# A change to a kernel

A Trainium2 kernel in raw Bass. Each change is traced through the code before it is run; then its result is given, and at the end why.

## The inputs

The reference program's inputs, by name, type and shape:

~~~text
x: float32 [64, 64, 512]
cond_1024: float32 [64, 256]
L0_cond_W3: float32 [256, 512]
L0_cond_b3: float32 [512]
L0_cond_W2: float32 [512, 512]
L0_cond_b2: float32 [512]
L0_ffn_W_base: float32 [512, 512]
L0_ffn_b_base: float32 [512]
L0_ffn_A_s: float32 [512, 16]
L0_ffn_B_s: float32 [16, 512]
L0_ffn_A_r: float32 [6, 512, 16]
L0_ffn_B_r: float32 [6, 16, 512]
L0_ffn_W_router: float32 [512, 6]
L0_ffn_b_router: float32 [6]
~~~

## The kernel

This version passes the check below. Parts that the changes do not touch are left out, as marked.

~~~python
import concourse.bass as bass
from concourse import mybir
from contextlib import ExitStack
def adaln_ffn(nc, x, cond, W3, b3, W2, b2, W_base, b_base, A_s, B_s, A_r, B_r, W_router, b_router, out):
    F32 = mybir.dt.float32
    F32R = mybir.dt.float32r
    ALU = mybir.AluOpType
    ACT = mybir.ActivationFunctionType
    AX = mybir.AxisListType
    P = 128
    B, N, D = x.shape
    Q = cond.shape[1]
    E, _, R = A_r.shape
    KC = D // P
    QC = Q // P
    TG = 512
    TT = TG // P
    BG = TG // N
    NG = B * N // TG
    S = 32
    NQ = P // S
    ONE = E
    SH = 16
    RO = 32
    WARM_LOAD, WARM_W3 = 9, 4
    assert ONE < SH and SH + R <= RO and RO + E * R == P and TT == KC and NG % 2 == 0 and NG >= 4
    x_groups = x.rearrange("b n d -> (b n) d").rearrange("(g t p) d -> g p t d", t=TT, p=P)
    x_quarters = x.rearrange("b n d -> (b n) d").rearrange("(g b i) (q f) -> g q i b f", b=TG // S, i=S, q=NQ)
    out_groups = out.rearrange("b n d -> (b n) d").rearrange("(g t p) d -> g p t d", t=TT, p=P)
    ctx = ExitStack()
    with ctx:
        def sb(name, shape, dt=F32):
            return ctx.enter_context(nc.sbuf_tensor(name, shape, dt))
        def bank(name):
            return ctx.enter_context(nc.psum_tensor(name, [P, 512], F32))
        def sem(name):
            return ctx.enter_context(nc.semaphore(name))
        edge = sb("edge", [P, 480])
        x_nat = [sb(f"x_nat{i}", [P, TT, D]) for i in range(2)]
        x_quart = [sb(f"x_quart{i}", [P, TG // S, KC * S]) for i in range(2)]
        xT = [sb(f"xT{i}", [P, TG]) for i in range(2)]
        out_nat = [sb(f"out_nat{i}", [P, TT, D]) for i in range(2)]
        x1_sum = sb("x1_sum", [P, KC, TG])
        x1_full = sb("x1_full", [P, KC, TG])
        x1_hi = [sb(f"x1_hi{i}", [P, KC, TG], F32R) for i in range(2)]
        x1_lo = [sb(f"x1_lo{i}", [P, KC, TG], F32R) for i in range(2)]
        y_hi = sb("y_hi", [P, KC, TG], F32R)
        y_lo = sb("y_lo", [P, KC, TG], F32R)
        h_sb = sb("h_sb", [P, TG])
        hw_full = sb("hw_full", [P, TG])
        hw_hi = sb("hw_hi", [P, TG], F32R)
        hw_lo = sb("hw_lo", [P, TG], F32R)
        W2_f = sb("W2_f", [P, KC, D])
        Wb_f = sb("Wb_f", [P, KC, D])
        Wd_f = sb("Wd_f", [P, KC, P])
        Wu_f = sb("Wu_f", [P, D])
        W2_hi = sb("W2_hi", [P, KC, D], F32R)
        W2_lo = sb("W2_lo", [P, KC, D], F32R)
        Wb_hi = sb("Wb_hi", [P, KC, D], F32R)
        Wb_lo = sb("Wb_lo", [P, KC, D], F32R)
# ... lines 61 to 68 left out
        vsum_head = sb("vsum_head", [P, KC, BG])
# ... lines 70 to 73 left out
        W3_sb = sb("W3_sb", [P, QC, D])
        cond_sb = sb("cond_sb", [B, Q])
        condT = sb("condT", [P, QC, B])
        qT = sb("qT", [P, KC, B])
        b3_sb = sb("b3_sb", [P, KC])
        b2_sb = sb("b2_sb", [P, KC])
        h_bias = sb("h_bias", [P, 1])
        ident = sb("ident", [P, P])
        earlier = sb("earlier", [P, E, E])
# ... lines 83 to 91 left out
        rden = sb("rden", [P, TT])
        w_full = sb("w_full", [P, TT, E])
        w_nat = sb("w_nat", [P, TT, S])
        w_pack = sb("w_pack", [P, TT, S], F32R)
        wT = sb("wT", [P, P])
        pick_one = sb("pick_one", [S, P])
        m2_ps = [bank(f"m2_ps{t}") for t in range(TT)]
        m1_ps = [bank(f"m1_ps{m}") for m in range(KC - 1)] + [m2_ps[2]]
        hT = bank("hT")
        q_ps = m1_ps
        head_ps = [m2_ps[0], m2_ps[1], m2_ps[3], hT]
        x_loaded = [sem(f"x_loaded{i}") for i in range(2)]
        head_loaded = [sem(f"head_loaded{t}") for t in range(TT)]
        head_turned = sem("head_turned")
        quart_loaded = [sem(f"quart_loaded{i}") for i in range(2)]
        stored = [sem(f"stored{i}") for i in range(2)]
        cond_loaded, W3_loaded, b3_loaded, b2_loaded = sem("cond_loaded"), sem("W3_loaded"), sem("b3_loaded"), sem("b2_loaded")
        W2_loaded = [sem(f"W2_loaded{c}") for c in range(KC)]
        Wb_loaded, Wd_loaded, Wu_loaded = sem("Wb_loaded"), sem("Wd_loaded"), sem("Wu_loaded")
        bias_loaded = sem("bias_loaded")
        idle_ready = sem("idle_ready")
        zeroed, ident_ready, const_ready = sem("zeroed"), sem("ident_ready"), sem("const_ready")
        bias_ready = sem("bias_ready")
        condT_done, condT_copied, q_done, qT_ready = sem("condT_done"), sem("condT_copied"), sem("q_done"), sem("qT_ready")
        W2_hi_ready, Wb_hi_ready, Wd_hi_ready, Wu_hi_ready = sem("W2_hi_ready"), sem("Wb_hi_ready"), sem("Wd_hi_ready"), sem("Wu_hi_ready")
        W2_lo_ready, Wb_lo_ready, Wd_lo_ready, Wu_lo_ready = sem("W2_lo_ready"), sem("Wb_lo_ready"), sem("Wd_lo_ready"), sem("Wu_lo_ready")
        vsum_head_ready = sem("vsum_head_ready")
        xT_ready, vsum_ready, x1_sum_ready, x1_full_ready = sem("xT_ready"), sem("vsum_ready"), sem("x1_sum_ready"), sem("x1_full_ready")
        x1_hi_ready, x1_lo_ready = sem("x1_hi_ready"), sem("x1_lo_ready")
        m1_done, y_full_ready, y_hi_ready, y_lo_ready = sem("m1_done"), sem("y_full_ready"), sem("y_hi_ready"), sem("y_lo_ready")
        h_done, h_ready = sem("h_done"), sem("h_ready")
# ... lines 123 to 128 left out
        GATE_STEPS = 9
        UP_TILES = (2, 0, 1, 3)
        block = ctx.enter_context(nc.Block())
        def per_batch(ap):
            return ap.rearrange("p (b n) -> p b n", n=N)
        def nth(g, par, unit):
            return (g + par) * (unit // 2)
        def turned(g, c):
            return KC * (g - 1) + c + 1
        def steps(eng, step):
            for g in range(3):
                step(g, g % 2)
            with eng.Fori(0, (NG - 4) // 2) as pair:
                for half in range(2):
                    step(pair * 2 + (3 + half), (3 + half) % 2)
            step(NG - 1, (NG - 1) % 2)
        def place(g):
            return tuple(isinstance(g, int) and g == n for n in (0, 1, NG - 1))
        def load_A_r(eng, chunks):
            for k in chunks:
                eng.dma_start(Wd_f[:, k, RO:P].rearrange("p (e r) -> p e r", r=R),
                              A_r[:, k * P:(k + 1) * P, :].rearrange("e p r -> p e r")).then_inc(Wd_loaded, 16)
        @block.sync
        def _(sp):
            def at(groups, g):
                if isinstance(g, int):
                    return groups[g]
                view = groups[bass.ds(g, 1)]
                return view.rearrange("a p t d -> (a p) t d") if len(view.shape) == 4 else \
                    view.rearrange("a q p t d -> (a q) p t d")
            def load_quarters(g, par):
                quarters = at(x_quarters, g)
                for q in range(NQ):
                    sp.dma_start(x_quart[par][q * S:(q + 1) * S, :, :], quarters[q]).then_inc(quart_loaded[par], 16)
            for t in range(TT):
                sp.dma_start(x_nat[0][:, t, :], x_groups[0][:, t, :]).then_inc(head_loaded[t], 16)
            sp.dma_start(W3_sb[:, :, :], W3.rearrange("(k p) d -> p k d", p=P)).then_inc(W3_loaded, 16)
            for c in range(KC):
                sp.dma_start(W2_f[:, c, :], W2.rearrange("(p c) n -> p c n", c=KC)[:, c, :]).then_inc(W2_loaded[c], 16)
            sp.dma_start(Wb_f[:, :, :], W_base.rearrange("(k p) d -> p k d", p=P)).then_inc(Wb_loaded, 16)
            sp.wait_ge(zeroed, 3)
            sp.dma_start(Wd_f[:, :, 0:E], W_router.rearrange("(k p) e -> p k e", p=P)).then_inc(Wd_loaded, 16)
            sp.dma_start(Wd_f[:, :, SH:SH + R], A_s.rearrange("(k p) r -> p k r", p=P)).then_inc(Wd_loaded, 16)
            load_A_r(sp, range(KC // 2, KC))
            load_quarters(1, 1)
            sp.dma_start(b2_sb[:, :], b2.rearrange("(k p) -> p k", p=P), allow_slow_non_contiguous=True).then_inc(b2_loaded, 16)
            sp.wait_ge(zeroed, 4)
            sp.dma_start(Wu_f[ONE:ONE + 1, :], b_base.rearrange("(a d) -> a d", a=1)).then_inc(Wu_loaded, 16)
            sp.dma_start(Wu_f[SH:SH + R, :], B_s).then_inc(Wu_loaded, 16)
            sp.dma_start(Wu_f[RO:P, :], B_r.rearrange("e r d -> (e r) d")).then_inc(Wu_loaded, 16)
            def store(g, par, added=(2, 3, 3, 4)):
                for t in range(TT):
                    sp.wait_ge(out_ready, TT * g + added[t])
                    sp.dma_start(at(out_groups, g)[:, t, :], out_nat[par][:, t, :]).then_inc(stored[par], 16)
            def step(g, par, first=False):
                if not (isinstance(g, int) and g + 2 >= NG):
                    if not first:
                        sp.wait_ge(xT_ready, turned(g, KC - 1))
                    load_quarters(g + 2, par)
                if not first:
                    store(g - 1, 1 - par)
                if not (isinstance(g, int) and g + 1 >= NG):
                    sp.dma_start(x_nat[1 - par][:, :, :], at(x_groups, g + 1)).then_inc(x_loaded[1 - par], 16)
                    sp.wait_ge(wT_ready, g + 1)
                    for q in range(NQ):
                        spread = wT[q * S:q * S + E, :].unsqueeze(1).to_broadcast([E, R, P])
                        sp.dma_start(gatesT[RO:P, q * P:(q + 1) * P], spread).then_inc(gates_spread, 16)
            step(0, 0, first=True)
            with sp.Fori(0, (NG - 4) // 2) as pair:
                for half in range(2):
                    step(pair * 2 + (1 + half), (1 + half) % 2)
            for g in range(NG - 3, NG):
                step(g, g % 2)
            store(NG - 1, (NG - 1) % 2, (1, 2, 3, 4))
            for par in range(2):
                sp.wait_ge(stored[par], 16 * TT * (NG // 2))
        @block.gpsimd
        def _(pool):
            nc.gpsimd.memset(ident[:, :], 0.0).then_inc(zeroed, 1)
            nc.gpsimd.memset(earlier[:, :, :], 1.0).then_inc(zeroed, 1)
            nc.gpsimd.memset(Wd_f[:, :, :], 0.0).then_inc(zeroed, 1)
            nc.gpsimd.memset(Wu_f[:, :], 0.0).then_inc(zeroed, 1)
            pool.wait_ge(zeroed, 2)
            nc.gpsimd.affine_select(out=ident[:, :], in_=ident[:, :], compare_op=ALU.not_equal, fill=1.0,
                                    base=0, pattern=[[-1, P]], channel_multiplier=1).then_inc(ident_ready, 1)
            nc.gpsimd.affine_select(out=earlier[:, :, :], in_=earlier[:, :, :], compare_op=ALU.is_gt, fill=0.0,
                                    base=0, pattern=[[1, E], [-1, E]], channel_multiplier=0).then_inc(const_ready, 1)
            nc.gpsimd.memset(w_pack[:, :, :].bitcast(F32), 0.0).then_inc(pick_step, 1)
            nc.gpsimd.memset(pick_one[:, :], 0.0).then_inc(pick_step, 1)
            nc.gpsimd.memset(w_nat[:, :, :], 0.0).then_inc(const_ready, 1)
            nc.gpsimd.memset(gatesT[0:RO, :], 1.0).then_inc(const_ready, 1)
            nc.gpsimd.memset(w_quads[:, :].bitcast(F32), 0.0).then_inc(const_ready, 1)
            pool.wait_ge(pick_step, 2)
            nc.gpsimd.memset(w_pack[:, :, 2 * E:2 * E + 1].bitcast(F32), 1.0).then_inc(const_ready, 1)
            experts = pick_one[:, RO:P].rearrange("p (e r) -> p e r", r=R)
            nc.gpsimd.affine_select(out=experts, in_=experts, compare_op=ALU.not_equal, fill=1.0,
                                    base=0, pattern=[[-1, E], [0, R]], channel_multiplier=1).then_inc(pick_step, 1)
            nc.gpsimd.affine_select(out=pick_one[:, 0:RO], in_=pick_one[:, 0:RO], compare_op=ALU.not_equal, fill=1.0,
                                    base=-2 * E, pattern=[[0, RO]], channel_multiplier=1).then_inc(pick_step, 1)
            pool.wait_ge(pick_step, 4)
            nc.gpsimd.affine_select(out=experts, in_=experts, compare_op=ALU.not_equal, fill=1.0,
                                    base=-E, pattern=[[-1, E], [0, R]], channel_multiplier=1).then_inc(pick_step, 1)
            def scale(g, c):
                n = KC * g + c
                pool.wait_ge(x1_sum_ready, n + 1)
                pool.wait_ge(x1_lo_ready, n + 1 - KC)
                nc.gpsimd.tensor_tensor(per_batch(x1_full[:, c, :]), per_batch(x1_sum[:, c, :]),
                                        qT[:, c, bass.ds(BG * g, BG)].unsqueeze(2).to_broadcast([P, BG, N]),
                                        ALU.mult).then_inc(x1_full_ready, 1)
            def W_rest(lo, full, hi, ready):
                nc.gpsimd.tensor_tensor(lo, full, hi.bitcast(F32), ALU.subtract).then_inc(ready, 1)
            for c in range(KC):
                pool.wait_ge(W2_hi_ready, c + 1)
                W_rest(W2_lo[:, c, :], W2_f[:, c, :], W2_hi[:, c, :], W2_lo_ready)
            pool.wait_ge(Wd_hi_ready, 1)
            W_rest(Wd_lo[:, :, :], Wd_f[:, :, :], Wd_hi[:, :, :], Wd_lo_ready)
            for k in range(KC):
                pool.wait_ge(Wb_hi_ready, k + 1)
                W_rest(Wb_lo[:, k, :], Wb_f[:, k, :], Wb_hi[:, k, :], Wb_lo_ready)
            scale(1, 0)
            scale(1, 1)
            pool.wait_ge(Wu_hi_ready, 1)
            W_rest(Wu_lo[:, :], Wu_f[:, :], Wu_hi[:, :], Wu_lo_ready)
            for c in range(2, KC):
                scale(1, c)
            with pool.Fori(2, NG) as g:
                for c in range(KC):
                    scale(g, c)
        @block.scalar
        def _(act):
            act.dma_start(cond_sb[:, :], cond).then_inc(cond_loaded, 16)
            act.dma_start(b3_sb[:, :], b3.rearrange("(p c) -> p c", c=KC)).then_inc(b3_loaded, 16)
            act.wait_ge(ident_ready, 1)
            nc.scalar.activation(h_bias[:, :], ident[:, ONE:ONE + 1], ACT.Copy).then_inc(bias_ready, 1)
            act.wait_ge(bias_ready, 1)
            act.dma_start(h_bias[0:E, :], b_router.rearrange("(e a) -> e a", a=1)).then_inc(bias_loaded, 16)
            def x1_split(g, par, c):
                act.wait_ge(x1_full_ready, KC * g + c + 1)
                nc.scalar.activation(x1_hi[par][:, c, :], x1_full[:, c, :], ACT.Copy).then_inc(x1_hi_ready, 1)
            def relu(g, m, first):
                n = KC * g + m
                act.wait_ge(m1_done, n + 1)
                nc.scalar.activation(y_hi[:, m, :], m1_ps[m][:, :], ACT.Relu,
                                     bias=b2_sb[:, m:m + 1]).then_inc(y_hi_ready, 1)
                nc.scalar.activation(m1_ps[m][:, :], m1_ps[m][:, :], ACT.Relu,
                                     bias=b2_sb[:, m:m + 1]).then_inc(y_full_ready, 1)
            act.wait_ge(condT_done, 1)
            nc.scalar.activation(condT[:, :, :], m1_ps[0][:, 0:QC * B].rearrange("p (k b) -> p k b", b=B), ACT.Copy).then_inc(condT_copied, 1)
            act.wait_ge(zeroed, 3)
            load_A_r(act, range(KC // 2))
            act.wait_ge(b3_loaded, 16)
            def q_relu(c):
                act.wait_ge(q_done, c + 1)
                nc.scalar.activation(qT[:, c, :], q_ps[c][:, 0:B], ACT.Relu,
                                     bias=b3_sb[:, c:c + 1]).then_inc(qT_ready, 1)
            def W2_split(c):
                act.wait_ge(W2_loaded[c], 16)
                nc.scalar.activation(W2_hi[:, c, :], W2_f[:, c, :], ACT.Copy).then_inc(W2_hi_ready, 1)
            def x1_split_head(c):
                act.wait_ge(x1_full_ready, c + 1)
                nc.scalar.activation(x1_hi[0][:, c, :], head_ps[c][:, :], ACT.Copy).then_inc(x1_hi_ready, 1)
            q_relu(0)
            W2_split(0)
            q_relu(1)
            x1_split_head(0)
            q_relu(2)
            x1_split_head(1)
            q_relu(3)
            W2_split(1)
            W2_split(2)
            x1_split_head(2)
            W2_split(3)
            act.wait_ge(Wd_loaded, 16 * (2 + KC))
            nc.scalar.activation(Wd_hi[:, :, :], Wd_f[:, :, :], ACT.Copy).then_inc(Wd_hi_ready, 1)
            x1_split_head(3)
            act.wait_ge(Wb_loaded, 16)
            for k in range(KC):
                nc.scalar.activation(Wb_hi[:, k, :], Wb_f[:, k, :], ACT.Copy).then_inc(Wb_hi_ready, 1)
            act.wait_ge(b2_loaded, 16)
            act.wait_ge(bias_loaded, 16)
            def pick_round():
                act.wait_ge(pick_step, 5)
                for q in range(NQ):
                    nc.scalar.activation(pick[q * S:(q + 1) * S, :], pick_one[:, :], ACT.Copy).then_inc(pick_ready, 1)
            def w_spread(g):
                act.wait_ge(wT_ready, NG)
                for q in range(NQ):
                    nc.scalar.activation(w_quads[q * S:(q + 1) * S, q * P:(q + 1) * P], wT[q * S:(q + 1) * S, :],
                                         ACT.Copy).then_inc(w_quads_ready, 1)
            def hw_split(toks, n):
                act.wait_ge(hw_ready, n)
                nc.scalar.activation(hw_hi[:, toks], hw_full[:, toks], ACT.Copy).then_inc(hw_hi_ready, 1)
            act.wait_ge(const_ready, 5)
            def step(g, par):
                first, second, last = place(g)
                def split(c):
                    if not last:
                        x1_split(g + 1, 1 - par, c)
                for m in range(KC):
                    relu(g, m, first)
                    if m == 0 and not first:
                        hw_split(slice(0, TG), g)
                    if not first and m >= (2 if second else 1):
                        split(m - (2 if second else 1))
                if first:
                    act.wait_ge(Wu_loaded, 48)
                    nc.scalar.activation(Wu_hi[:, :], Wu_f[:, :], ACT.Copy).then_inc(Wu_hi_ready, 1)
                    pick_round()
                act.wait_ge(h_done, g + 1)
                if not first:
                    act.wait_ge(logit_ready, g)
                for q in range(NQ):
                    nc.scalar.activation(h_head[q * S:(q + 1) * S, :], hT[0:S, q * P:(q + 1) * P], ACT.Identity,
                                         bias=h_bias[0:S, 0:1]).then_inc(h_head_ready, 1)
                if last:
                    nc.scalar.activation(h_sb[:, :], hT[:, :], ACT.Identity, bias=h_bias[:, 0:1]).then_inc(h_ready, 1)
                if first:
                    split(0)
                    split(1)
                if second:
                    split(2)
                act.wait_ge(logit_ready, g + 1)
                nc.scalar.activation(expo[:, :, :], logit[:, :, :], ACT.Exp).then_inc(expo_ready, 1)
                if first:
                    split(2)
                if last:
                    w_spread(g)
                split(3)
                if last:
                    hw_split(slice(0, TG // 2), g + 1)
                    hw_split(slice(TG // 2, TG), g + 2)
            steps(act, step)
        @block.vector
        def _(dve):
            nc.vector.memset(idle[:, :], 0.0).then_inc(idle_ready, 1)
            def turn_x(g, par, c):
                if c == 0:
                    dve.wait_ge(quart_loaded[par], nth(g, par, 16 * NQ))
                nc.vector.transpose(xT[c % 2][:, :], x_quart[par][:, :, :].rearrange("p b (i c) -> p c b i", c=KC)[:, c]).then_inc(xT_ready, 1)
            def sum_x(g, c):
                dve.wait_ge(xT_ready, turned(g, c))
                nc.vector.tensor_reduce(vsum[c % 2][:, :], per_batch(xT[c % 2][:, :]), AX.X,
                                        ALU.add).then_inc(vsum_ready, 1)
            def add_sum(g, c):
                dve.wait_ge(vsum_ready, turned(g, c))
                dve.wait_ge(x1_full_ready, KC * g + c + 1 - KC)
                nc.vector.scalar_tensor_tensor(
                    out=per_batch(x1_sum[:, c, :]), in0=per_batch(xT[c % 2][:, :]), scalar=float(N),
                    in1=vsum[c % 2][:, :].unsqueeze(2).to_broadcast([P, BG, N]),
                    op0=ALU.mult, op1=ALU.add).then_inc(x1_sum_ready, 1)
            def x1_rest(g, par, c):
                dve.wait_ge(x1_hi_ready, KC * g + c + 1)
                nc.vector.tensor_tensor(x1_lo[par][:, c, :], x1_full[:, c, :],
                                        x1_hi[par][:, c, :].bitcast(F32), ALU.subtract).then_inc(x1_lo_ready, 1)
            def y_rest(g, m):
                dve.wait_ge(y_full_ready, KC * g + m + 1)
                nc.vector.tensor_tensor(y_lo[:, m, :], m1_ps[m][:, :],
                                        y_hi[:, m, :].bitcast(F32), ALU.subtract).then_inc(y_lo_ready, 1)
            def sum_head(c):
                dve.wait_ge(head_turned, c + 1)
                nc.vector.tensor_reduce(vsum_head[:, c, :], per_batch(head_ps[c][:, :]), AX.X,
                                        ALU.add).then_inc(vsum_head_ready, 1)
                dve.wait_ge(vsum_head_ready, c + 1)
                nc.vector.scalar_tensor_tensor(
                    out=per_batch(head_ps[c][:, :]), in0=per_batch(head_ps[c][:, :]), scalar=float(N),
                    in1=vsum_head[:, c, :].unsqueeze(2).to_broadcast([P, BG, N]),
                    op0=ALU.mult, op1=ALU.add).then_inc(x1_sum_ready, 1)
            def scale_head(c):
                dve.wait_ge(qT_ready, c + 1)
                dve.wait_ge(x1_sum_ready, c + 1)
                nc.vector.tensor_tensor(per_batch(head_ps[c][:, :]), per_batch(head_ps[c][:, :]),
                                        qT[:, c, 0:BG].unsqueeze(2).to_broadcast([P, BG, N]),
                                        ALU.mult).then_inc(x1_full_ready, 1)
            def rest_head(c):
                dve.wait_ge(x1_hi_ready, c + 1)
                nc.vector.tensor_tensor(x1_lo[0][:, c, :], head_ps[c][:, :],
                                        x1_hi[0][:, c, :].bitcast(F32), ALU.subtract).then_inc(x1_lo_ready, 1)
            sum_head(0)
            sum_head(1)
            scale_head(0)
            scale_head(1)
            rest_head(0)
            sum_head(2)
            scale_head(2)
            rest_head(1)
            sum_head(3)
            scale_head(3)
            rest_head(2)
            rest_head(3)
            dve.wait_ge(const_ready, 5)
            def rank_experts(g):
                done = GATE_STEPS * g
                dve.wait_ge(h_head_ready, NQ * (g + 1))
                nc.vector.transpose(h_nat[:, :, :], h_head[:, :].rearrange("p (b i) -> p b i", i=S)).then_inc(gate_step, 1)
                dve.wait_ge(gate_step, done + 1)
                nc.vector.tensor_reduce(lmax[:, :], gate_logits, AX.X, ALU.max).then_inc(gate_step, 1)
                dve.wait_ge(gate_step, done + 2)
                nc.vector.tensor_tensor(logit[:, :, :], gate_logits,
                                        lmax[:, :].unsqueeze(2).to_broadcast([P, TT, E]),
                                        ALU.subtract).then_inc(logit_ready, 1)
                dve.wait_ge(logit_ready, g + 1)
                nc.vector.tensor_tensor(diff[:, :, :, :],
                                        logit[:, :, :].unsqueeze(2).to_broadcast([P, TT, E, E]),
                                        logit[:, :, :].unsqueeze(3).to_broadcast([P, TT, E, E]),
                                        ALU.subtract).then_inc(gate_step, 1)
                dve.wait_ge(gate_step, done + 3)
                flat = "p t e j -> p t (e j)"
                nc.vector.scalar_tensor_tensor(
                    out=tie[:, :, :, :].rearrange(flat), in0=diff[:, :, :, :].rearrange(flat), scalar=0.0,
                    in1=earlier[:, :, :].rearrange("p e j -> p (e j)").unsqueeze(1).to_broadcast([P, TT, E * E]),
                    op0=ALU.is_ge, op1=ALU.mult).then_inc(gate_step, 1)
                dve.wait_ge(gate_step, done + 4)
                nc.vector.scalar_tensor_tensor(
                    out=beats[:, :, :, :].rearrange(flat), in0=diff[:, :, :, :].rearrange(flat), scalar=0.0,
                    in1=tie[:, :, :, :].rearrange(flat), op0=ALU.is_gt, op1=ALU.max).then_inc(gate_step, 1)
                dve.wait_ge(gate_step, done + 5)
                nc.vector.tensor_reduce(rank[:, :, :], beats[:, :, :, :], AX.X, ALU.add).then_inc(gate_step, 1)
            def gates(g, last):
                done = GATE_STEPS * g
                dve.wait_ge(expo_ready, g + 1)
                nc.vector.tensor_reduce(den[:, :], expo[:, :, :], AX.X, ALU.add).then_inc(gate_step, 1)
                dve.wait_ge(gate_step, done + 7)
                nc.vector.scalar_tensor_tensor(out=expo_top[:, :, :], in0=rank[:, :, :], scalar=1.5,
# ... lines 452 to 467 left out
            def weigh(g):
                if not (isinstance(g, int) and g == 0):
                    dve.wait_ge(hw_hi_ready, g)
                dve.wait_ge(gates_spread, 16 * NQ * (g + 1))
                nc.vector.scalar_tensor_tensor(out=hw_full[:, :], in0=hT[:, :], scalar=h_bias[:, 0:1],
                                               in1=gatesT[:, :], op0=ALU.add, op1=ALU.mult).then_inc(hw_ready, 1)
            def weigh_last(toks):
                dve.wait_ge(hw_hi_ready, NG - 1)
                dve.wait_ge(h_ready, 1)
                dve.wait_ge(gates_done, 1)
                nc.vector.tensor_tensor(hw_full[:, toks], hT[:, toks], h_sb[:, toks], ALU.mult).then_inc(hw_ready, 1)
            def hw_rest(toks, n):
                dve.wait_ge(hw_hi_ready, n)
                nc.vector.tensor_tensor(hw_lo[:, toks], hw_full[:, toks], hw_hi[:, toks].bitcast(F32),
                                        ALU.subtract).then_inc(hw_lo_ready, 1)
# ... lines 483 to 496 left out
                def turn(*chunks):
                    for c in () if last else chunks:
                        turn_x(g + 1, 1 - par, c)
                def total(*chunks):
                    for c in () if last else chunks:
                        sum_x(g + 1, c)
                        add_sum(g + 1, c)
                def rest(*chunks):
                    for c in () if last else chunks:
                        x1_rest(g + 1, 1 - par, c)
                def weigh_before():
                    weigh(g - 1)
                def hw_rest_before():
                    hw_rest(slice(0, TG), g)
# ... lines 511 to 578 left out
        def _(pe):
            def keep_warm(n):
                for _ in range(n):
                    nc.tensor.matmul(m2_ps[2][:, :], idle[:, 0:P], idle[:, :], start=True, stop=True)
            pe.wait_ge(idle_ready, 1)
            keep_warm(WARM_LOAD)
            pe.wait_ge(ident_ready, 1)
            pe.wait_ge(cond_loaded, 16)
            for k in range(QC):
                last = nc.tensor.transpose(m1_ps[0][:, k * B:(k + 1) * B], cond_sb[:, k * P:(k + 1) * P], ident[0:B, 0:B])
            last.then_inc(condT_done, 1)
            for t in range(TT):
                pe.wait_ge(head_loaded[t], 16)
                for c in range(KC):
                    turn = nc.tensor.transpose(head_ps[c][:, t * P:(t + 1) * P],
                                               x_nat[0][:, t, :].rearrange("p (f c) -> p c f", c=KC)[:, c], ident[:, :])
                    if t == TT - 1:
                        turn.then_inc(head_turned, 1)
            keep_warm(WARM_W3)
            def product(psum, terms, start, stop):
                for i, (lhsT, rhs) in enumerate(terms):
                    mm = nc.tensor.matmul(psum, lhsT, rhs, start=start and i == 0,
                                          stop=stop and i == len(terms) - 1)
                return mm
            def m1(g, par, m):
# ... lines 604 to 606 left out
                for k in range(KC):
                    if m == 0:
                        pe.wait_ge(x1_lo_ready, KC * g + k + 1)
                    mm = product(m1_ps[m][:, :], [(W2_hi[:, k, cols], x1_hi[par][:, k, :]),
                                                 (W2_hi[:, k, cols], x1_lo[par][:, k, :]),
                                                 (W2_lo[:, k, cols], x1_hi[par][:, k, :])], k == 0, k == KC - 1)
                mm.then_inc(m1_done, 1)
            def q(c):
                for k in range(QC):
                    mm = nc.tensor.matmul(q_ps[c][:, 0:B], W3_sb[:, k, :].rearrange("p (f c) -> p c f", c=KC)[:, c],
                                          condT[:, k, :], start=(k == 0), stop=(k == QC - 1))
                mm.then_inc(q_done, 1)
            def m1_first():
                def chunk(m, k, W, x1):
                    return nc.tensor.matmul(m1_ps[m][:, :], W[:, k, m * P:(m + 1) * P], x1[0][:, k, :],
                                            start=k == 0 and W is W2_hi and x1 is x1_hi,
                                            stop=k == KC - 1 and x1 is x1_lo)
                for k in range(KC // 2):
                    pe.wait_ge(x1_hi_ready, k + 1)
                    pe.wait_ge(W2_hi_ready, k + 1)
                    for m in range(KC):
                        if k == 0:
                            pe.wait_ge(qT_ready, m + 1)
                        chunk(m, k, W2_hi, x1_hi)
                    pe.wait_ge(W2_lo_ready, k + 1)
                    for m in range(KC):
                        chunk(m, k, W2_lo, x1_hi)
                    pe.wait_ge(x1_lo_ready, k + 1)
                    for m in range(KC):
                        chunk(m, k, W2_hi, x1_lo)
                for tiles in ((0, 1), (2, 3)):
                    for k in range(KC // 2, KC):
                        pe.wait_ge(x1_hi_ready, k + 1)
                        pe.wait_ge(W2_lo_ready, k + 1)
                        for m in tiles:
                            chunk(m, k, W2_hi, x1_hi)
                            chunk(m, k, W2_lo, x1_hi)
                            pe.wait_ge(x1_lo_ready, k + 1)
                            last = chunk(m, k, W2_hi, x1_lo)
                            if k == KC - 1:
                                last.then_inc(m1_done, 1)
            def h(g, k, first):
                if k == 0 and first:
                    pe.wait_ge(Wd_lo_ready, 1)
                elif k == 0:
                    pe.wait_ge(hw_ready, g)
                pe.wait_ge(y_hi_ready, KC * g + k + 1)
                product(hT[:, :], [(Wd_hi[:, k, :], y_hi[:, k, :]),
                                   (Wd_lo[:, k, :], y_hi[:, k, :])], k == 0, False)
                pe.wait_ge(y_lo_ready, KC * g + k + 1)
                mm = product(hT[:, :], [(Wd_hi[:, k, :], y_lo[:, k, :])], False, k == KC - 1)
                if k == KC - 1:
                    mm.then_inc(h_done, 1)
            def m2(t, k, first):
                toks = slice(t * P, (t + 1) * P)
                if first and t == 0:
                    pe.wait_ge(Wb_lo_ready, k + 1)
                product(m2_ps[t][:, :], [(y_hi[:, k, toks], Wb_hi[:, k, :]),
                                        (y_hi[:, k, toks], Wb_lo[:, k, :]),
                                        (y_lo[:, k, toks], Wb_hi[:, k, :])], k == 0, False)
            def up(tiles, n):
                for i, t in enumerate(tiles):
                    toks = slice(t * P, (t + 1) * P)
                    if i == 0:
                        pe.wait_ge(hw_hi_ready, n)
                    product(m2_ps[t][:, :], [(hw_hi[:, toks], Wu_hi[:, :]),
                                            (hw_hi[:, toks], Wu_lo[:, :])], False, False)
                    if i == 0:
                        pe.wait_ge(hw_lo_ready, n)
                    product(m2_ps[t][:, :], [(hw_lo[:, toks], Wu_hi[:, :])], False, True).then_inc(m2_done, 1)
            def expand():
                pe.wait_ge(pick_ready, NQ)
                pe.wait_ge(h_ready, 1)
                pe.wait_ge(w_quads_ready, NQ)
                nc.tensor.matmul(hT[:, :], pick[:, :], w_quads[:, :], start=True, stop=True).then_inc(gates_done, 1)
            pe.wait_ge(W3_loaded, 16)
            pe.wait_ge(condT_copied, 1)
            for c in range(KC):
                q(c)
            def step(g, par):
                first, second, last = place(g)
                if first:
                    m1_first()
                else:
                    for m in range(KC - 1):
                        m1(g, par, m)
                    up(UP_TILES, g)
                    m1(g, par, KC - 1)
                for k in range(KC - 1):
                    h(g, k, first)
                    if first:
                        m2(0, k, first)
                if not first:
                    pe.wait_ge(out_ready, TT * (g - 1) + 2)
                    m2(0, 0, first)
                    m2(0, 1, first)
                h(g, KC - 1, first)
                if not first:
                    m2(0, 2, first)
                m2(0, 3, first)
                if not first:
                    pe.wait_ge(out_ready, TT * g)
                others = [(t, k) for t in range(1, TT) for k in range(KC)]
                if not last:
                    for t, k in others:
                        m2(t, k, first)
                    if first:
                        pe.wait_ge(Wu_lo_ready, 1)
                else:
                    for t, k in others[:-3]:
                        m2(t, k, first)
                    expand()
                    for t, k in others[-3:]:
                        m2(t, k, first)
                    up(range(TT // 2), g + 1)
                    up(range(TT // 2, TT), g + 2)
            steps(pe, step)
_INS = ['x', 'cond_1024', 'L0_cond_W3', 'L0_cond_b3', 'L0_cond_W2', 'L0_cond_b2', 'L0_ffn_W_base', 'L0_ffn_b_base',
        'L0_ffn_A_s', 'L0_ffn_B_s', 'L0_ffn_A_r', 'L0_ffn_B_r', 'L0_ffn_W_router', 'L0_ffn_b_router']
_OUTS = [((64, 64, 512), 'float32')]
def kernel(**inputs):
# ... lines 728 to 733 left out
    for name in _INS:
        a = _np.ascontiguousarray(inputs[name])
        arrays[f"in_{name}_dram"] = a
        args.append(nc.dram_tensor(f"in_{name}_dram", a.shape, _mybir.dt.from_np(a.dtype), kind="ExternalInput").ap())
    for i, (shape, dtype) in enumerate(_OUTS):
        dt = _mybir.dt.from_np(_np.dtype(dtype))
        args.append(nc.dram_tensor(f"out_{i}_dram", shape, dt, kind="ExternalOutput").ap())
# ... lines 741 to 744 left out
~~~

## The check

Each version is built for the chip and then run in the instruction-level simulator with its race detector on. The run must end, and the outputs must be finite and agree with the reference within bounds. A version can fail by a data race, a semaphore race, a deadlock, NaN or inf, wrong values, a read of memory that it has not written, or a refusal by the build. The simulator fills memory that was never written with NaN and refuses most reads of bytes that still belong to an earlier tile. The race detector takes semaphore waits and drains, with what follows from them, as order. Queue order serves between TensorE's matmuls and transposes, except in the row-tile case below; on another engine it does not order a compute instruction's write after an earlier compute instruction's read, whatever the distance. It also counts as data races, when nothing orders them, two engines on one PSUM bank and 32-partition quadrant, reads included; two matmuls from different row tiles of one tiling mode into one bank and quadrant; and two Pool instructions in which different Q7 cores both read or both write the same 16 partitions, the cores being counted from each operand's start partition. A wait on an engine's compute instruction covers its earlier compute instructions. Most reads of SBUF or PSUM bytes last written under another tensor's name are refused, padding included.

## Change 1, to the kernel above

~~~diff
--- before.py
+++ after.py
@@ -22,7 +22,7 @@
     ONE = E
     SH = 16
     RO = 32
-    WARM_LOAD, WARM_W3 = 9, 4
+    WARM_LOAD, WARM_COND, WARM_SUM = 7, 1, 4
     assert ONE < SH and SH + R <= RO and RO + E * R == P and TT == KC and NG % 2 == 0 and NG >= 4
     x_groups = x.rearrange("b n d -> (b n) d").rearrange("(g t p) d -> g p t d", t=TT, p=P)
     x_quarters = x.rearrange("b n d -> (b n) d").rearrange("(g b i) (q f) -> g q i b f", b=TG // S, i=S, q=NQ)
@@ -43,6 +43,7 @@
         x1_sum = sb("x1_sum", [P, KC, TG])
         x1_full = sb("x1_full", [P, KC, TG])
         x1_hi = [sb(f"x1_hi{i}", [P, KC, TG], F32R) for i in range(2)]
+        q_nat = x1_full[0:B, 0, :].rearrange("b (c f) -> b c f", c=KC)
         x1_lo = [sb(f"x1_lo{i}", [P, KC, TG], F32R) for i in range(2)]
         y_hi = sb("y_hi", [P, KC, TG], F32R)
         y_lo = sb("y_lo", [P, KC, TG], F32R)
@@ -95,17 +96,20 @@
         w_pack = sb("w_pack", [P, TT, S], F32R)
         wT = sb("wT", [P, P])
         pick_one = sb("pick_one", [S, P])
-        m2_ps = [bank(f"m2_ps{t}") for t in range(TT)]
+        head_ps = ctx.enter_context(nc.psum_tensor("head_ps", [P, 2, 2, 2, TG // 2], F32))
+        m2_ps = [head_ps[:, 0, 0].rearrange("p a n -> p (a n)"), head_ps[:, 0, 1].rearrange("p a n -> p (a n)"), bank("m2_ps2"),
+                 head_ps[:, 1, 0].rearrange("p a n -> p (a n)")]
         m1_ps = [bank(f"m1_ps{m}") for m in range(KC - 1)] + [m2_ps[2]]
-        hT = bank("hT")
-        q_ps = m1_ps
-        head_ps = [m2_ps[0], m2_ps[1], m2_ps[3], hT]
+        hT = head_ps[:, 1, 1].rearrange("p a n -> p (a n)")
+        q_ps, qT_ps = m1_ps[1], m1_ps[2]
+        def head_x(c):
+            return head_ps[:, c % 2, :, c // 2, :]
         x_loaded = [sem(f"x_loaded{i}") for i in range(2)]
         head_loaded = [sem(f"head_loaded{t}") for t in range(TT)]
         head_turned = sem("head_turned")
         quart_loaded = [sem(f"quart_loaded{i}") for i in range(2)]
         stored = [sem(f"stored{i}") for i in range(2)]
-        cond_loaded, W3_loaded, b3_loaded, b2_loaded = sem("cond_loaded"), sem("W3_loaded"), sem("b3_loaded"), sem("b2_loaded")
+        cond_loaded, W3_loaded, b3_loaded, b2_loaded = sem("cond_loaded"), [sem(f"W3_loaded{k}") for k in range(QC)], sem("b3_loaded"), sem("b2_loaded")
         W2_loaded = [sem(f"W2_loaded{c}") for c in range(KC)]
         Wb_loaded, Wd_loaded, Wu_loaded = sem("Wb_loaded"), sem("Wd_loaded"), sem("Wu_loaded")
         bias_loaded = sem("bias_loaded")
@@ -113,6 +117,7 @@
         zeroed, ident_ready, const_ready = sem("zeroed"), sem("ident_ready"), sem("const_ready")
         bias_ready = sem("bias_ready")
         condT_done, condT_copied, q_done, qT_ready = sem("condT_done"), sem("condT_copied"), sem("q_done"), sem("qT_ready")
+        q_copied, q_turned, half_sum_ready = sem("q_copied"), sem("q_turned"), sem("half_sum_ready")
         W2_hi_ready, Wb_hi_ready, Wd_hi_ready, Wu_hi_ready = sem("W2_hi_ready"), sem("Wb_hi_ready"), sem("Wd_hi_ready"), sem("Wu_hi_ready")
         W2_lo_ready, Wb_lo_ready, Wd_lo_ready, Wu_lo_ready = sem("W2_lo_ready"), sem("Wb_lo_ready"), sem("Wd_lo_ready"), sem("Wu_lo_ready")
         vsum_head_ready = sem("vsum_head_ready")
@@ -160,18 +165,18 @@
                 quarters = at(x_quarters, g)
                 for q in range(NQ):
                     sp.dma_start(x_quart[par][q * S:(q + 1) * S, :, :], quarters[q]).then_inc(quart_loaded[par], 16)
+            for k in range(QC):
+                sp.dma_start(W3_sb[:, k, :], W3[k * P:(k + 1) * P, :]).then_inc(W3_loaded[k], 16)
             for t in range(TT):
                 sp.dma_start(x_nat[0][:, t, :], x_groups[0][:, t, :]).then_inc(head_loaded[t], 16)
-            sp.dma_start(W3_sb[:, :, :], W3.rearrange("(k p) d -> p k d", p=P)).then_inc(W3_loaded, 16)
             for c in range(KC):
                 sp.dma_start(W2_f[:, c, :], W2.rearrange("(p c) n -> p c n", c=KC)[:, c, :]).then_inc(W2_loaded[c], 16)
             sp.dma_start(Wb_f[:, :, :], W_base.rearrange("(k p) d -> p k d", p=P)).then_inc(Wb_loaded, 16)
             sp.wait_ge(zeroed, 3)
             sp.dma_start(Wd_f[:, :, 0:E], W_router.rearrange("(k p) e -> p k e", p=P)).then_inc(Wd_loaded, 16)
             sp.dma_start(Wd_f[:, :, SH:SH + R], A_s.rearrange("(k p) r -> p k r", p=P)).then_inc(Wd_loaded, 16)
-            load_A_r(sp, range(KC // 2, KC))
+            load_A_r(sp, range(KC))
             load_quarters(1, 1)
-            sp.dma_start(b2_sb[:, :], b2.rearrange("(k p) -> p k", p=P), allow_slow_non_contiguous=True).then_inc(b2_loaded, 16)
             sp.wait_ge(zeroed, 4)
             sp.dma_start(Wu_f[ONE:ONE + 1, :], b_base.rearrange("(a d) -> a d", a=1)).then_inc(Wu_loaded, 16)
             sp.dma_start(Wu_f[SH:SH + R, :], B_s).then_inc(Wu_loaded, 16)
@@ -240,11 +245,15 @@
             for c in range(KC):
                 pool.wait_ge(W2_hi_ready, c + 1)
                 W_rest(W2_lo[:, c, :], W2_f[:, c, :], W2_hi[:, c, :], W2_lo_ready)
+            def Wb_rest(k):
+                pool.wait_ge(Wb_hi_ready, k + 1)
+                W_rest(Wb_lo[:, k, :], Wb_f[:, k, :], Wb_hi[:, k, :], Wb_lo_ready)
+            Wb_rest(0)
+            Wb_rest(1)
             pool.wait_ge(Wd_hi_ready, 1)
             W_rest(Wd_lo[:, :, :], Wd_f[:, :, :], Wd_hi[:, :, :], Wd_lo_ready)
-            for k in range(KC):
-                pool.wait_ge(Wb_hi_ready, k + 1)
-                W_rest(Wb_lo[:, k, :], Wb_f[:, k, :], Wb_hi[:, k, :], Wb_lo_ready)
+            Wb_rest(2)
+            Wb_rest(3)
             scale(1, 0)
             scale(1, 1)
             pool.wait_ge(Wu_hi_ready, 1)
@@ -258,6 +267,7 @@
         def _(act):
             act.dma_start(cond_sb[:, :], cond).then_inc(cond_loaded, 16)
             act.dma_start(b3_sb[:, :], b3.rearrange("(p c) -> p c", c=KC)).then_inc(b3_loaded, 16)
+            act.dma_start(b2_sb[:, :], b2.rearrange("(k p) -> p k", p=P), allow_slow_non_contiguous=True).then_inc(b2_loaded, 16)
             act.wait_ge(ident_ready, 1)
             nc.scalar.activation(h_bias[:, :], ident[:, ONE:ONE + 1], ACT.Copy).then_inc(bias_ready, 1)
             act.wait_ge(bias_ready, 1)
@@ -274,36 +284,35 @@
                                      bias=b2_sb[:, m:m + 1]).then_inc(y_full_ready, 1)
             act.wait_ge(condT_done, 1)
             nc.scalar.activation(condT[:, :, :], m1_ps[0][:, 0:QC * B].rearrange("p (k b) -> p k b", b=B), ACT.Copy).then_inc(condT_copied, 1)
-            act.wait_ge(zeroed, 3)
-            load_A_r(act, range(KC // 2))
             act.wait_ge(b3_loaded, 16)
             def q_relu(c):
-                act.wait_ge(q_done, c + 1)
-                nc.scalar.activation(qT[:, c, :], q_ps[c][:, 0:B], ACT.Relu,
+                act.wait_ge(q_turned, 1)
+                nc.scalar.activation(qT[:, c, :], qT_ps[:, c * B:(c + 1) * B], ACT.Relu,
                                      bias=b3_sb[:, c:c + 1]).then_inc(qT_ready, 1)
             def W2_split(c):
                 act.wait_ge(W2_loaded[c], 16)
                 nc.scalar.activation(W2_hi[:, c, :], W2_f[:, c, :], ACT.Copy).then_inc(W2_hi_ready, 1)
             def x1_split_head(c):
                 act.wait_ge(x1_full_ready, c + 1)
-                nc.scalar.activation(x1_hi[0][:, c, :], head_ps[c][:, :], ACT.Copy).then_inc(x1_hi_ready, 1)
-            q_relu(0)
+                nc.scalar.activation(x1_hi[0][:, c, :].rearrange("p (h n) -> p h n", h=2), head_x(c), ACT.Copy).then_inc(x1_hi_ready, 1)
+            def Wb_split(k):
+                nc.scalar.activation(Wb_hi[:, k, :], Wb_f[:, k, :], ACT.Copy).then_inc(Wb_hi_ready, 1)
+            for c in range(KC):
+                q_relu(c)
             W2_split(0)
-            q_relu(1)
             x1_split_head(0)
-            q_relu(2)
+            for c in range(1, KC):
+                W2_split(c)
             x1_split_head(1)
-            q_relu(3)
-            W2_split(1)
-            W2_split(2)
+            act.wait_ge(Wb_loaded, 16)
+            Wb_split(0)
+            Wb_split(1)
             x1_split_head(2)
-            W2_split(3)
+            Wb_split(2)
+            Wb_split(3)
             act.wait_ge(Wd_loaded, 16 * (2 + KC))
             nc.scalar.activation(Wd_hi[:, :, :], Wd_f[:, :, :], ACT.Copy).then_inc(Wd_hi_ready, 1)
             x1_split_head(3)
-            act.wait_ge(Wb_loaded, 16)
-            for k in range(KC):
-                nc.scalar.activation(Wb_hi[:, k, :], Wb_f[:, k, :], ACT.Copy).then_inc(Wb_hi_ready, 1)
             act.wait_ge(b2_loaded, 16)
             act.wait_ge(bias_loaded, 16)
             def pick_round():
@@ -384,37 +393,43 @@
                 dve.wait_ge(y_full_ready, KC * g + m + 1)
                 nc.vector.tensor_tensor(y_lo[:, m, :], m1_ps[m][:, :],
                                         y_hi[:, m, :].bitcast(F32), ALU.subtract).then_inc(y_lo_ready, 1)
-            def sum_head(c):
-                dve.wait_ge(head_turned, c + 1)
-                nc.vector.tensor_reduce(vsum_head[:, c, :], per_batch(head_ps[c][:, :]), AX.X,
+            def q_copy(chunks):
+                dve.wait_ge(q_done, 1)
+                nc.vector.tensor_copy(q_nat[:, chunks, :],
+                                      q_ps[0:B, :].rearrange("b (f c) -> b c f", c=KC)[:, chunks]).then_inc(q_copied, 1)
+            def sum_head(c, half, n):
+                x_half, some = head_x(c)[:, half], slice(half * (BG // 2), (half + 1) * (BG // 2))
+                dve.wait_ge(head_turned, KC * half + (c | 2) + 1)
+                nc.vector.tensor_reduce(vsum_head[:, c, some], per_batch(x_half), AX.X,
                                         ALU.add).then_inc(vsum_head_ready, 1)
-                dve.wait_ge(vsum_head_ready, c + 1)
+                dve.wait_ge(vsum_head_ready, n)
                 nc.vector.scalar_tensor_tensor(
-                    out=per_batch(head_ps[c][:, :]), in0=per_batch(head_ps[c][:, :]), scalar=float(N),
-                    in1=vsum_head[:, c, :].unsqueeze(2).to_broadcast([P, BG, N]),
-                    op0=ALU.mult, op1=ALU.add).then_inc(x1_sum_ready, 1)
+                    out=per_batch(x_half), in0=per_batch(x_half), scalar=float(N),
+                    in1=vsum_head[:, c, some].unsqueeze(2).to_broadcast([P, BG // 2, N]),
+                    op0=ALU.mult, op1=ALU.add).then_inc(half_sum_ready if half == 0 else x1_sum_ready, 1)
             def scale_head(c):
                 dve.wait_ge(qT_ready, c + 1)
+                dve.wait_ge(half_sum_ready, c + 1)
                 dve.wait_ge(x1_sum_ready, c + 1)
-                nc.vector.tensor_tensor(per_batch(head_ps[c][:, :]), per_batch(head_ps[c][:, :]),
-                                        qT[:, c, 0:BG].unsqueeze(2).to_broadcast([P, BG, N]),
-                                        ALU.mult).then_inc(x1_full_ready, 1)
+                x_both = head_x(c).rearrange("p h (b n) -> p h b n", n=N)
+                nc.vector.tensor_tensor(x_both, x_both, qT[:, c, 0:BG].rearrange("p (h b) -> p h b", h=2).unsqueeze(3)
+                                        .to_broadcast([P, 2, BG // 2, N]), ALU.mult).then_inc(x1_full_ready, 1)
             def rest_head(c):
                 dve.wait_ge(x1_hi_ready, c + 1)
-                nc.vector.tensor_tensor(x1_lo[0][:, c, :], head_ps[c][:, :],
-                                        x1_hi[0][:, c, :].bitcast(F32), ALU.subtract).then_inc(x1_lo_ready, 1)
-            sum_head(0)
-            sum_head(1)
+                halves = "p (h n) -> p h n"
+                nc.vector.tensor_tensor(x1_lo[0][:, c, :].rearrange(halves, h=2), head_x(c),
+                                        x1_hi[0][:, c, :].bitcast(F32).rearrange(halves, h=2), ALU.subtract).then_inc(x1_lo_ready, 1)
+            q_copy(slice(0, 1))
+            q_copy(slice(1, KC))
+            for c in range(KC):
+                sum_head(c, 0, c + 1)
+            sum_head(0, 1, KC + 1)
             scale_head(0)
-            scale_head(1)
-            rest_head(0)
-            sum_head(2)
-            scale_head(2)
-            rest_head(1)
-            sum_head(3)
-            scale_head(3)
-            rest_head(2)
-            rest_head(3)
+            for c in range(1, KC):
+                sum_head(c, 1, KC + c + 1)
+                rest_head(c - 1)
+                scale_head(c)
+            rest_head(KC - 1)
             dve.wait_ge(const_ready, 5)
             def rank_experts(g):
                 done = GATE_STEPS * g
@@ -587,14 +602,27 @@
             for k in range(QC):
                 last = nc.tensor.transpose(m1_ps[0][:, k * B:(k + 1) * B], cond_sb[:, k * P:(k + 1) * P], ident[0:B, 0:B])
             last.then_inc(condT_done, 1)
-            for t in range(TT):
-                pe.wait_ge(head_loaded[t], 16)
-                for c in range(KC):
-                    turn = nc.tensor.transpose(head_ps[c][:, t * P:(t + 1) * P],
-                                               x_nat[0][:, t, :].rearrange("p (f c) -> p c f", c=KC)[:, c], ident[:, :])
-                    if t == TT - 1:
-                        turn.then_inc(head_turned, 1)
-            keep_warm(WARM_W3)
+            def turn_head(tiles):
+                for t in tiles:
+                    pe.wait_ge(head_loaded[t], 16)
+                    for c in range(KC):
+                        turn = nc.tensor.transpose(head_x(c)[:, t // 2, (t % 2) * P:(t % 2 + 1) * P],
+                                                   x_nat[0][:, t, :].rearrange("p (f c) -> p c f", c=KC)[:, c], ident[:, :])
+                        if t % 2 == 1:
+                            turn.then_inc(head_turned, 1)
+            keep_warm(WARM_COND)
+            pe.wait_ge(condT_copied, 1)
+            for k in range(QC):
+                pe.wait_ge(W3_loaded[k], 16)
+                q = nc.tensor.matmul(q_ps[0:B, :], condT[:, k, :], W3_sb[:, k, :], start=(k == 0), stop=(k == QC - 1))
+            q.then_inc(q_done, 1)
+            turn_head(range(TT // 2))
+            for c in range(KC):
+                pe.wait_ge(q_copied, min(c + 1, 2))
+                turn = nc.tensor.transpose(qT_ps[:, c * B:(c + 1) * B], q_nat[:, c, :], ident[0:B, 0:B])
+            turn.then_inc(q_turned, 1)
+            turn_head(range(TT // 2, TT))
+            keep_warm(WARM_SUM)
             def product(psum, terms, start, stop):
                 for i, (lhsT, rhs) in enumerate(terms):
                     mm = nc.tensor.matmul(psum, lhsT, rhs, start=start and i == 0,
@@ -611,22 +639,17 @@
                                                  (W2_hi[:, k, cols], x1_lo[par][:, k, :]),
                                                  (W2_lo[:, k, cols], x1_hi[par][:, k, :])], k == 0, k == KC - 1)
                 mm.then_inc(m1_done, 1)
-            def q(c):
-                for k in range(QC):
-                    mm = nc.tensor.matmul(q_ps[c][:, 0:B], W3_sb[:, k, :].rearrange("p (f c) -> p c f", c=KC)[:, c],
-                                          condT[:, k, :], start=(k == 0), stop=(k == QC - 1))
-                mm.then_inc(q_done, 1)
             def m1_first():
                 def chunk(m, k, W, x1):
                     return nc.tensor.matmul(m1_ps[m][:, :], W[:, k, m * P:(m + 1) * P], x1[0][:, k, :],
                                             start=k == 0 and W is W2_hi and x1 is x1_hi,
                                             stop=k == KC - 1 and x1 is x1_lo)
-                for k in range(KC // 2):
+                for k in range(KC - 1):
                     pe.wait_ge(x1_hi_ready, k + 1)
                     pe.wait_ge(W2_hi_ready, k + 1)
                     for m in range(KC):
-                        if k == 0:
-                            pe.wait_ge(qT_ready, m + 1)
+                        if k == 0 and m == 2:
+                            pe.wait_ge(qT_ready, KC)
                         chunk(m, k, W2_hi, x1_hi)
                     pe.wait_ge(W2_lo_ready, k + 1)
                     for m in range(KC):
@@ -634,17 +657,14 @@
                     pe.wait_ge(x1_lo_ready, k + 1)
                     for m in range(KC):
                         chunk(m, k, W2_hi, x1_lo)
-                for tiles in ((0, 1), (2, 3)):
-                    for k in range(KC // 2, KC):
-                        pe.wait_ge(x1_hi_ready, k + 1)
-                        pe.wait_ge(W2_lo_ready, k + 1)
-                        for m in tiles:
-                            chunk(m, k, W2_hi, x1_hi)
-                            chunk(m, k, W2_lo, x1_hi)
-                            pe.wait_ge(x1_lo_ready, k + 1)
-                            last = chunk(m, k, W2_hi, x1_lo)
-                            if k == KC - 1:
-                                last.then_inc(m1_done, 1)
+                k = KC - 1
+                pe.wait_ge(x1_hi_ready, k + 1)
+                pe.wait_ge(W2_lo_ready, k + 1)
+                for m in range(KC):
+                    chunk(m, k, W2_hi, x1_hi)
+                    chunk(m, k, W2_lo, x1_hi)
+                    pe.wait_ge(x1_lo_ready, k + 1)
+                    chunk(m, k, W2_hi, x1_lo).then_inc(m1_done, 1)
             def h(g, k, first):
                 if k == 0 and first:
                     pe.wait_ge(Wd_lo_ready, 1)
@@ -679,10 +699,6 @@
                 pe.wait_ge(h_ready, 1)
                 pe.wait_ge(w_quads_ready, NQ)
                 nc.tensor.matmul(hT[:, :], pick[:, :], w_quads[:, :], start=True, stop=True).then_inc(gates_done, 1)
-            pe.wait_ge(W3_loaded, 16)
-            pe.wait_ge(condT_copied, 1)
-            for c in range(KC):
-                q(c)
             def step(g, par):
                 first, second, last = place(g)
                 if first:
~~~

### Trace

**Step 1. Hunks.**
- Warm-up counts become 7, 1, 4.
- `q_nat` is a view of `x1_full[0:B, 0, :]`, shape [64, 4, 128].
- `head_ps` is one PSUM tensor [P,2,2,2,256]. `m2_ps[0]`, `m2_ps[1]`, `m2_ps[3]` and `hT` become views of it. `q_ps = m1_ps[1]`, `qT_ps = m1_ps[2]`.
- `W3_loaded` becomes a list of QC semaphores. `q_copied`, `q_turned` and `half_sum_ready` are new.
- SP: W3 loads per chunk, all of A_r loads here, the b2 load leaves.
- Pool: `Wb_rest` is reordered around the Wd subtract.
- ACT: the b2 load is added, `load_A_r` and `wait_ge(zeroed, 3)` are removed, `q_relu` reads `qT_ps`, and the splits are reordered.
- DVE: `q_copy` is new, `sum_head` works by halves, and the head order is new.
- PE: q is computed as [B, D] and then transposed, `turn_head` runs in two parts, `m1_first` is reshaped, and the old `q` is removed.

Parts of `add_x`, `gates`, `kernel` and `step` are left out; nothing below rests on them.

**Step 2. Banks.** With D=512 and B=N=64: KC=4, BG=8, and QC=8 going by the name `cond_1024`. `head_ps` holds 2048 fp32, which is four banks. `head_ps[:, i, j]` is 512 contiguous elements, relative bank 2i+j. With `m2_ps2` and three `m1_ps` banks the total is 8. `head_x(c)[:, h]` lies in bank 2(c%2)+h, columns (c//2)·256 onward. Chunks 0 and 2 share banks 0 and 1; chunks 1 and 3 share banks 2 and 3. Before the change each chunk had its own bank. The Trainium skill, page "PSUM — Partial Sum Buffer", states that two engines on one bank and quadrant collide even on disjoint columns and even when both read. Every cross-engine pair on these banks needs a wait.

**Step 3. q path.** PE waits `condT_copied` and `W3_loaded[k]`, then accumulates [64, 512] into `m1_ps[1]`, which is one bank. `q_done` goes to 1. `q_copy` waits `q_done >= 1` and writes `q_nat[:, 0:1]`, then `q_nat[:, 1:4]`, so `q_copied` is 1, then 2. PE waits 1, 2, 2, 2 before reading chunk c, so every byte read is written under `x1_full`.

The transpose gives `qT_ps[f, c·64+b] = q[b, f·4+c]`, matching the `(p c)` layout of `b3_sb`. The four outputs fill columns 0 to 255. ACT reads them after `q_turned`.

Is `q_nat` overwritten too early? Pool's `scale(1, 0)` writes `x1_full[:, 0]` after `x1_lo_ready >= 1`. That follows `rest_head(0)`, then `scale_head(0)`, then `qT_ready`, then `q_turned`. The PE reads are complete by then.

**Step 4. PE against DVE in the head.** `head_turned` increments on t=1 (values 1 to 4) and t=3 (values 5 to 8). `sum_head(c, 0)` waits `(c|2)+1`, which is 3, 4, 3, 4. Bank 0 is last written by t=1, c=2 (value 3), and bank 2 by t=1, c=3 (value 4). Tiles 2 and 3 write only banks 1 and 3. Half 1 waits 7, 8, 7, 8, and these match the last writes to banks 1 and 3. `vsum_head_ready` values n=1..8 follow DVE order. These waits close the PE side.

**Step 5. ACT against DVE in the head.** The DVE order is: four half-0 sums, `sum(0,1)`, `scale(0)`, `sum(1,1)`, `rest(0)`, `scale(1)`, `sum(2,1)`, `rest(1)`, `scale(2)`, `sum(3,1)`, `rest(2)`, `scale(3)`, `rest(3)`. ACT's `x1_split_head(c)` waits `x1_full_ready >= c+1`, which covers `scale(c)` and every earlier DVE instruction.
- Split 0 reads banks 0 and 1. Meanwhile DVE runs `sum(1,1)` on bank 3. `rest(0)` waits `x1_hi_ready >= 1` before it touches banks 0 and 1. `sum(2,1)` on bank 1 comes after that wait.
- Split 1 reads banks 2 and 3. Meanwhile `sum(2,1)` uses bank 1. `rest(1)` waits 2 and comes before `sum(3,1)` on bank 3.
- Split 2 reads banks 0 and 1 beside `sum(3,1)` on bank 3. `rest(2)` waits 3.
- Split 3 reads banks 2 and 3, and only `rest(3)` follows, waiting 4.

No pair shares a bank without a wait.

**Step 6. DVE neighbours.** Same-byte pairs are covered. The reduce and the in-place write are ordered by `vsum_head_ready`, the sums and the scale by `half_sum_ready` and `x1_sum_ready`, the scale and the rest through ACT. `sum(2,1)` after `rest(0)` touches other columns on the same engine. `x1_sum_ready` still reaches 4 in the head, one per chunk. `scale_head` pairs half h, batch b with `qT` column 4h+b, matching tokens 256h+64b. Each instruction has one PSUM input, its operands have three free dims at most, and its PSUM writes are fp32.

**Step 7. `m1_first` taking over banks.** It starts after `x1_hi_ready >= 1`, which comes from ACT after all four `q_relu` and the `condT` copy. That covers `m1_ps[0]` and `m1_ps[2]`; the `qT_ready >= 4` wait repeats it. DVE's read of `m1_ps[1]` is covered by PE's `q_copied >= 2`. `keep_warm` writes `m2_ps[2]`, its own bank, in PE queue order before `start=True`.

For k=3 the wait `W2_hi_ready` is absent. `W2_lo_ready >= 4` follows Pool's wait on `W2_hi_ready >= 4`, which supplies it. Each bank m gets one start (k=0) and one stop (k=3, `x1_lo`). `m1_done` counts m=0..3 in order.

`h(0)` and `m2` write `head_ps` banks after `x1_lo_ready >= 4`, the last DVE head access, which itself follows split 3.

**Step 8. Loads and removed waits.** `Wd_loaded` gets 2+4 DMAs, 96 in total, equal to `16 * (2 + KC)`. The ACT wait on `zeroed >= 3` guarded its A_r loads, and SP's identical wait now precedes them. ACT's read of `Wd_f` inherits it through `Wd_loaded`. b2 has a single DMA, still waited on before `relu`. The removed `W3_loaded` and `condT_copied` waits reappear before the q matmuls.

**Step 9. Is there a cycle?** Pool finishes all `W2_lo` first, needing `W2_hi` 1 to 4. ACT issues those after split 0 and waits only on loads. `Wb_rest(0)` and `Wb_rest(1)` need `Wb_split`, which comes after split 1 and needs DVE's `scale(1)` and the `Wb_loaded` load. `scale(1)` needs `rest(0)`, then split 0. Splits 2 and 3 need DVE and `head_turned`, which PE reaches after `q_copied`, and stand behind ACT's waits on loads, of which `Wd_loaded` needs Pool's memsets, which come first; `q_copy` needs only `q_done`. `Wb_lo_ready` still counts k in order, and each `Wb_rest` reads the partitions its own cores serve. Every wait is reachable.

**Step 10. Weighing.** The traced waits, counts, layouts and bank pairs all close. The riskiest new access is `sum_head(2, 1)` on bank 1, which ACT's `x1_split_head(0)` also reads. It is closed by `dve.wait_ge(x1_hi_ready, c + 1)` in `rest_head(0)`, placed ahead of it. Residual risk lies in instructions spanning two banks and in the lines left out. The forecast is a pass.

Verdict before the run: it passes the check (chance of passing: 80 in 100).

### Result

The version passed the check. It also gave the right result on a Trainium2 chip.

## Why change 1 passed

A near version failed with a data race:

~~~text
PsumBankConflict: PSUM bank conflict (core 0): Activation READ(m1_ps2) and the earlier PE WRITE(m1_ps2) both use PSUM bank 7, partitions 0-31, and nothing orders them: the earlier instruction is PE instruction #24 and engine Activation is only synchronized with PE instructions through #21.
Prior Instruction I-1343 :  PE Matmult wait:S[q_copied]>=2 out=[dt.float32@m1_ps2_set+192:[[512, 128], [1, 64]]] in=[dt.float32@ident_set:[[128, 64], [1, 64]], dt.float32@x1_full_set+384:[[2048, 64], [1, 128]]] start_tensor_calc=True stop_tensor_calc=True is_transpose=True tile_size=(64, 128) tile_position=(0, 0)  update:S[q_turned]++1
[cut]
~~~

From that version to this one:

~~~diff
--- before.py
+++ after.py
@@ -287,5 +287,5 @@
             act.wait_ge(b3_loaded, 16)
             def q_relu(c):
-                act.wait_ge(q_turned, c + 1)
+                act.wait_ge(q_turned, 1)
                 nc.scalar.activation(qT[:, c, :], qT_ps[:, c * B:(c + 1) * B], ACT.Relu,
                                      bias=b3_sb[:, c:c + 1]).then_inc(qT_ready, 1)
@@ -620,5 +620,6 @@
             for c in range(KC):
                 pe.wait_ge(q_copied, min(c + 1, 2))
-                nc.tensor.transpose(qT_ps[:, c * B:(c + 1) * B], q_nat[:, c, :], ident[0:B, 0:B]).then_inc(q_turned, 1)
+                turn = nc.tensor.transpose(qT_ps[:, c * B:(c + 1) * B], q_nat[:, c, :], ident[0:B, 0:B])
+            turn.then_inc(q_turned, 1)
             turn_head(range(TT // 2, TT))
             keep_warm(WARM_SUM)
~~~

The tightest new place is `qT_ps`, which is `m1_ps[2]`, one PSUM bank. Four PE transposes fill columns 0 to 255, 64 each, on all 128 partitions, and ACT's `q_relu` reads them chunk by chunk. The deciding rule comes from the Trainium skill, page "PSUM — Partial Sum Buffer": two engines on one bank and quadrant collide even on disjoint columns. The check counts it the same way, and the message agrees.

The near version incremented `q_turned` on every transpose and waited `act.wait_ge(q_turned, c + 1)`. `q_relu(0)` could then read columns 0 to 63 while later transposes still wrote the bank. The message names I-1343, the c=3 transpose: output offset 192 = 3·64, input `x1_full` offset 384 = 3·128, PE #24. ACT was synchronized only through #21, three instructions earlier, the c=0 transpose. The reader is therefore likely `q_relu(0)`.

This version keeps one increment, `turn.then_inc(q_turned, 1)`, placed after the loop on the c=3 transpose, and `act.wait_ge(q_turned, 1)` holds every read behind it. A wait on that instruction covers the three earlier ones. The same rule governs the shared `head_ps` banks, where the `(c | 2) + 1` wait and `dve.wait_ge(x1_hi_ready, c + 1)` keep the engines apart.

The trace in hindsight. Steps 2 to 5 decided it: step 2 set the bank rule, steps 4 and 5 closed the `head_ps` pairs. Two points are false, and neither changes the verdict. Step 9 says that ACT issues `W2_hi` 1 to 4 after split 0, but `W2_split(0)` stands before `x1_split_head(0)`; it waits only on its load, so no cycle follows. Step 3 closed `qT_ps` with "ACT reads them after `q_turned`", which holds, but it left unsaid that the single increment sits on the last transpose, the point the near version broke; step 10 ranked another access riskiest. Step 2's QC=8, taken from the name `cond_1024`, does not fit the message: counting one per printed PE instruction, 7 + QC + 1 + QC + 8 come before the c=0 transpose, and #21 for that transpose gives QC=2. No wait or bank pair in the trace rests on QC. D, B and N agree with `_OUTS`; step 1 noted the left-out lines. The build, the check and the right result on the chip settle step 10's doubts about two-bank operands and the unprinted lines for this version.

To carry over. When several PE writes are packed into disjoint columns of one PSUM bank and ScalarE or VectorE reads them, check that the reader's first wait covers the last PE write to that bank and quadrant, not only the write of its own columns.
